# A change to a kernel

A Trainium2 kernel in raw Bass. Each change is traced through the code before it is run; then its result is given, and at the end why.

## The inputs

From the reference program:

~~~python
kernel_name = 'mk_xattn_seq_d4_seqx_r8_01e98c'
~~~

The reference program's inputs, by name, type and shape:

~~~text
x: float32 [16, 128, 256]
ctx_1024: float32 [16, 128, 128]
pos_1xS: int32 [1, 128]
mask_BxS_ik0: int32 [16, 128]
mask_BxS2_bk0: bool [16, 128]
L0_xattn_W_mem: float32 [256, 128]
L0_xattn_W_gate: float32 [256, 512]
L0_xattn_b_gate: float32 [256]
L0_xattn_norm_w: float32 [256]
L1_xattn_ln_in_w: float32 [256]
L1_xattn_ln_post_attn_w: float32 [256]
L1_xattn_ln_post_cross_w: float32 [256]
L1_xattn_v_qkv: float32 [256, 768]
L1_xattn_l_qkv: float32 [256, 768]
L1_xattn_v_dense: float32 [256, 256]
L1_xattn_l_dense: float32 [256, 256]
L1_xattn_cq_w: float32 [256, 128]
L1_xattn_ckv_w: float32 [128, 256]
L1_xattn_cdense_w: float32 [128, 256]
L1_xattn_v_gate: float32 [256, 688]
L1_xattn_v_up: float32 [256, 688]
L1_xattn_v_down: float32 [688, 256]
L1_xattn_l_gate: float32 [256, 688]
L1_xattn_l_up: float32 [256, 688]
L1_xattn_l_down: float32 [688, 256]
L2_xattn_ln_q_g: float32 [256]
L2_xattn_ln_q_b: float32 [256]
L2_xattn_Wq: float32 [256, 1024]
L2_xattn_Wkv: float32 [128, 2048]
L2_xattn_Wo: float32 [1024, 256]
L2_xattn_attn_gate: float32 [1]
L2_xattn_ln_ff_g: float32 [256]
L2_xattn_ln_ff_b: float32 [256]
L2_xattn_W1: float32 [256, 1024]
L2_xattn_W2: float32 [1024, 256]
L2_xattn_ff_gate: float32 [1]
L3_xattn_ln_q_g: float32 [256]
L3_xattn_ln_q_b: float32 [256]
L3_xattn_Wq: float32 [256, 1024]
L3_xattn_Wkv: float32 [128, 2048]
L3_xattn_Wo: float32 [1024, 256]
L3_xattn_attn_gate: float32 [1]
L3_xattn_ln_ff_g: float32 [256]
L3_xattn_ln_ff_b: float32 [256]
L3_xattn_W1: float32 [256, 1024]
L3_xattn_W2: float32 [1024, 256]
L3_xattn_ff_gate: float32 [1]
~~~

## The kernel

This version passes the check below. Parts that the changes do not touch are left out, as marked.

~~~python
from contextlib import ExitStack
import numpy as np
# ... lines 3 to 8 stand in the diff
ALU = mybir.AluOpType
ACT = mybir.ActivationFunctionType
AX_X = mybir.AxisListType.X
P = 128
B = 16
D = 256
DC = D // P
ROWS = 2
UNITS = 2
ITERS = B // (ROWS * UNITS)
TOK = ROWS * P
BANKS = 8
BANK = 512
HEADS = 16
# ... lines 23 to 27 left out
INNER = HEADS * HD2
IC = INNER // P
EXPERTS = 2
FF1 = 688
F1C = -(-FF1 // P)
FF2 = 1024
F2C = FF2 // P
# ... lines 35 to 38 left out
P_RING = 4
# ... lines 40 to 42 left out
def layout(parts):
    table, at = {}, 0
# ... lines 45 to 48 left out
W0, W0_COLS = layout([("mem", 1, D), ("gate", 2 * DC, D)])
W1A, W1A_COLS = layout([("qkv0", DC, 3 * D), ("qkv1", DC, 3 * D), ("dense0", DC, D), ("dense1", DC, D),
                        ("cq", DC, P), ("ckv", 1, 2 * P), ("cdense", 1, D)])
W1B, W1B_COLS = layout([("gate0", DC, F1C * P), ("up0", DC, F1C * P), ("gate1", DC, F1C * P),
                        ("up1", DC, F1C * P), ("down0", F1C, D), ("down1", F1C, D)])
# ... lines 54 to 60 stand in the diff
def here(*steps):
    return [(s, 0) for s in steps]
def ahead(*steps):
    return [(s, 1) for s in steps]
def attention(streams):
# ... lines 66 to 77 left out
def weave(slots, *sides):
    filled = [list(slot) for slot in slots]
    for steps, first, last in sides:
        n = last - first + 1
        for i, s in enumerate(steps):
            if s[0]:
                filled[first + i * n // len(steps)].append(s)
    return [s for slot in filled for s in slot]
def pre_memory(u):
    return [(k, u) for k in ("memT", "mem", "score0", "turn0", "mix0")]
def pre_self(u):
    return [("xvT", u), ("xlT", u), ("qk", u, 0), ("qk", u, 1), ("kT", u), ("v1", u), ("qT", u)] + spreads("self", u)
def spreads(kind, u):
    return [("spread", kind, u, b, half) for b in range(ROWS) for half in range(2)]
# ... lines 92 to 101 stand in the diff
        return [s for s in first[0:1] + second[0:1] + first[1:3] + second[1:2] + first[3:] + second[2:] if s[0]]
    return half(A_, here(*pre_memory(B_))) + half(B_, ahead(*norms) + ahead(*pre))
def steps_self(norms, pre):
    n = ROWS * GROUPS
    sides = []
    for u in range(UNITS):
        keys = spreads("cross", u)
        for slot, steps in ((0, [("ck", u), ("cv", u), ("mask", u, 0), keys[0]]), (1, [keys[1], ("maskedT", u, 0)]),
                            (2, [("mask", u, 1)]), (3, [keys[2], ("maskedT", u, 1)]),
                            (4, [("dense", u), ("norm_cross", u)]), (5, [("scale", "cross", u), keys[3]]),
                            (6, [("nT", u)]), (7, [("cq", u)])):
# ... lines 113 to 121 left out
def steps_mlp1(norms, pre):
    def hidden(u):
        return [(k, u, e, j) for e in range(EXPERTS) for j in range(F1C // 2) for k in ("gate1", "up1")]
    h = len(hidden(A_))
    return weave([here(s) for s in hidden(A_) + hidden(B_) + [("down", A_), ("down", B_)]],
# ... lines 127 to 133 stand in the diff
        return [("oT2", u, b, j) for b in range(ROWS) for j in range(2)] + [("wo", u), ("end", u)]
    n = ROWS * GROUPS
    return weave(attention([("media", A_), ("media", B_)]),
                 (here(*pre_attn2(B_)), 0, n - 2),
                 (here(*tail(A_)), n + SKEW_O, n + SKEW_O + 2),
# ... lines 139 to 141 left out
def steps_ff2(norms, pre):
    def hidden(u):
        return [("w1", u, j) for j in range(F2C // 2)]
    h = F2C // 2
    return weave([here(s) for s in hidden(A_) + hidden(B_) + [("w2", A_), ("w2", B_)]],
# ... lines 147 to 153 stand in the diff
EVENTS = {
    "memT": "mm copied", "mem": "mm copied", "score0": "mm max exp", "turn0": "mm copied",
    "mix0": "mm rinv normed", "mixT": "mm copied", "gate0": "mm biased",
    "out0": "tanh gated fused stats aggr square mean eps rstd",
    "norm_self": "stats aggr square mean eps pow rstd", "norm_mlp": "stats aggr square mean eps pow rstd",
    "norm_cross": "stats aggr square mean eps rstd", "norm_q": "stats aggr eps rstd",
# ... lines 160 to 172 stand in the diff
        self.index = index
        self.layer, self.weave, norm, pre = PLAN[index]
        self.norms = [(f"norm_{norm}", u) for u in range(UNITS)] + [("scale", norm, u) for u in range(UNITS)] if norm else []
        self.pre = pre(A_)
        body = self.body = self.weave(self.norms, self.pre)
# ... lines 178 to 189 stand in the diff
        kind = step[0]
        before = PRIME.get((kind, event), 0) + self.base.get(kind, 0)
        return it * self.of_kind[kind] + (before + self.place[step] + 1)
    def earlier(self, step, n):
        same = sorted((s for s in self.place if s[0] == step[0]), key=self.place.get)
        at = self.place[step] - n
        return same[at % len(same)], -(at // len(same))
PHASES = []
for _i in range(len(PLAN)):
    PHASES.append(Phase(_i, PHASES[-1].after if PHASES else {}))
# ... lines 200 to 217 stand in the diff
                sems[kind, e] = ctx.enter_context(nc.semaphore(f"{kind}_{e}"))
        def sem(name):
            return ctx.enter_context(nc.semaphore(name))
        consts_in = sem("consts_in")
        weights_att = sem("weights_att")
        weights_ff = sem("weights_ff")
        x_in = [sem(f"x_in{u}") for u in range(UNITS)]
        xT_in = [sem(f"xT_in{u}") for u in range(UNITS)]
        ctx_in = [sem(f"ctx_in{u}") for u in range(UNITS)]
        setup_v = sem("setup_vector")
        setup_p = sem("setup_pool")
        setup_pe = sem("setup_tensor")
        setup_a = sem("setup_scalar")
        zeroed = sem("zeroed")
        primed = sem("primed")
# ... lines 233 to 247 stand in the diff
        rinv = sb("rinv", [P, 2, QUAD])
        rsum0 = sb("rsum0", [P, UNITS, ROWS])
        rinv0 = sb("rinv0", [P, UNITS, ROWS])
        stats = sb("stats", [P, UNITS, ROWS, 6])
        aggr = sb("aggr", [P, UNITS, ROWS, 2])
# ... lines 253 to 264 left out
        vec = sb("vec", [P, DC * 11])
# ... lines 266 to 279 left out
        def rot_of(u, b):
            both_ = (hT[u][:, 2048:3072], xn[u][:, :, :, :].rearrange("p b e d -> p (b e d)"))[b]
            return both_[:, 0:BANK], both_[:, BANK:2 * BANK]
        def qk_of(u, b):
            return o[u][:, b * BANK:(b + 1) * BANK]
# ... lines 285 to 290 stand in the diff
            w = head_width(kind) + 1
            at = ROWS * HEADS * (HD1 + 1) if kind == "cross" else 0
            return v[u][:, at:at + ROWS * HEADS * w].rearrange("p (b h w) -> p b h w", b=ROWS, h=HEADS)
        class View:
            pass
        views = []
        for u in range(UNITS):
# ... lines 298 to 300 left out
            w.oT1 = h[:, 512:1536].rearrange("p (b e c t) -> p b e c t", b=ROWS, e=EXPERTS, c=DC)
            w.cqT = h[:, 1536:1792]
            w.coT = h[:, 1792:2048]
            w.qT2 = h[:, 0:IC * TOK].rearrange("p (m t) -> p m t", m=IC)
# ... lines 305 to 310 stand in the diff
            w.k2 = kbd[u][:, :].rearrange("p (m b s t) -> p m b s t", m=IC, b=ROWS, s=2)
            w.x0 = o[u][:, 0:512].rearrange("p (b d) -> p b d", b=ROWS)
            w.mix = o[u][:, 512:1024].rearrange("p (b d) -> p b d", b=ROWS)
            w.z = o[u][:, 1024:1536].rearrange("p (b d) -> p b d", b=ROWS)
            w.fused = o[u][:, 1536:2048].rearrange("p (b d) -> p b d", b=ROWS)
# ... lines 316 to 320 left out
        def out_of(kind, u, b, g):
            w = head_width(kind)
            at = {"self": b * D, "cross": 512 + b * P, "media": b * INNER}[kind] + (1024 if kind != "media" else 0)
            return o[u][:, at + g * QUAD * w:at + (g + 1) * QUAD * w].rearrange("p (h w) -> p h w", w=w)
        def rows(it, u):
            return bass.ds(it * (UNITS * ROWS) + u * ROWS, ROWS)
        def row(it, u, b):
# ... lines 328 to 333 stand in the diff
            return [s for s in ph.own if s[0] in LAST and s[1] == u][0]
        def run(eng, stages, ready=None):
            for ph in PHASES:
                if ready:
# ... lines 338 to 350 left out
        ATT_LOADS = {1: 1, 3: 2, 5: 3}
        FF_LOADS = {0: 1, 2: 2, 4: 3, 6: 4}
# ... lines 353 to 355 left out
        def _(sp):
            for dst, src in ((rope_tab, "rope_tab"), (token, "token"), (pos_i, "pos"), (tt, "tt"), (media, "media"),
                             (gates, "gates"), (ident, "ident"), (causal, "causal"), (head_rows, "head_rows"),
                             (vec, "vec"), (rows0, "rows0")):
                sp.dma_start(dst[:, :] if len(dst.shape) == 2 else dst[:, :, :], dram[src]).then_inc(consts_in, 16)
            sp.dma_start(w_ff[:, 0:W0_COLS], dram["w0"]).then_inc(weights_ff, 16)
            sp.dma_start(w_att[:, 0:W1A_COLS], dram["w1a"]).then_inc(weights_att, 16)
            for (kind, event), n in PRIME.items():
                if n:
                    sp.sem_inc(sems[kind, event], n)
            sp.sem_inc(primed, 1)
            def load_ctx(ph, it, u, reader):
                wait(sp, ph, it, reader, "mm", back=1)
                sp.dma_start(ctxT[u][:, :].rearrange("p (b t) -> p b t", b=ROWS),
                             dram["ctxT"][:, rows(it, u), :]).then_inc(ctx_in[u], 16)
            def ended(ph):
                wait(sp, ph, ITERS - 1, ("end", B_), "done")
            for ph in PHASES:
                if ph.index == 0:
                    with sp.Fori(0, ITERS) as it:
                        for u in range(UNITS):
                            wait(sp, ph, it, ("gate0", u), "mm", back=1)
# ... lines 378 to 380 left out
                            wait(sp, ph, it, ("out0", u), "fused", back=1)
                            sp.dma_start(views[u].x0, dram["x"][:, rows(it, u), :]).then_inc(x_in[u], 16)
                if ph.index == 1:
                    for u in range(UNITS):
                        wait(sp, PHASES[0], ITERS - 1, ("mem", u), "mm")
                        load_ctx(ph, 0, u, ("cv", u))
                    ended(PHASES[0])
                    sp.dma_start(w_ff[:, 0:W1B_COLS], dram["w1b"]).then_inc(weights_ff, 16)
# ... lines 389 to 392 left out
                    sp.dma_start(w_att[:, 0:W2A_COLS], dram["w2a"]).then_inc(weights_att, 16)
                if ph.index in (3, 5):
                    reader = lambda u: ("v2", u, ROWS - 1, 1)
                    for u in range(UNITS):
                        before, last = (PHASES[1], ("cv", u)) if ph.index == 3 else (PHASES[3], reader(u))
                        wait(sp, before, ITERS - 1, last, "mm")
                        load_ctx(ph, 0, u, reader(u))
                    ended(PHASES[ph.index - 1])
                    sp.dma_start(w_ff[:, 0:W2B_COLS], dram["w2b" if ph.index == 3 else "w3b"])\
                      .then_inc(weights_ff, 16)
# ... lines 403 to 405 left out
                    if ph.index == 3:
                        ended(ph)
                        sp.dma_start(w_att[:, 0:W2A_COLS], dram["w3a"]).then_inc(weights_att, 16)
                if ph.index == 6:
                    with sp.Fori(0, ITERS) as it:
                        for u in range(UNITS):
                            wait(sp, ph, it, ("end", u), "done")
                            sp.dma_start(out[:, rows(it, u), :], x_all[:, rows(it, u), :]).then_inc(out_done, 16)
            sp.wait_ge(out_done, 16 * ITERS * UNITS)
        @block.tensor
# ... lines 416 to 421 stand in the diff
                bank = ps[dst_of]
                for i, src in enumerate(blocks):
                    t = pe.transpose(bank[:, i * P:(i + 1) * P], src, ident[:])
                done(t, s)
# ... lines 426 to 432 left out
            def mem(ph, it, s, bank):
# ... lines 434 to 438 left out
            def score0(ph, it, s, bank):
# ... lines 440 to 442 left out
                wait(pe, ph, it, ("memT", u), "copied")
# ... lines 444 to 451 left out
            def mix0(ph, it, s, bank):
                u = s[1]
                wait(pe, ph, it, ("turn0", u), "copied")
                wait(pe, ph, it, ("mem", u), "copied")
# ... lines 456 to 462 left out
            def gate0(ph, it, s, bank):
                u = s[1]
                wg = weight(w_ff, W0, "gate")
                wait(pe, ph, it, ("mixT", u), "copied")
# ... lines 467 to 471 left out
            def expertT(ph, it, s, bank):
                u, e = s[1], 0 if s[0] == "xvT" else 1
                wait(pe, ph, it, ("scale", "self" if ph.index == 1 else "mlp", u), "xn")
                turn(s, ph.bank[s], [xn[u][:, b, e, c * P:(c + 1) * P] for c in range(DC) for b in range(ROWS)])
            def qk(ph, it, s, bank):
                u, b = s[1:]
                wait(pe, ph, it, ("xvT", u), "copied")
                wait(pe, ph, it, ("xlT", u), "copied")
# ... lines 480 to 484 left out
            def v1(ph, it, s, bank):
# ... lines 486 to 492 left out
            def qkT(ph, it, s, bank):
                u, at = s[1], 0 if s[0] == "qT" else D
                wait(pe, ph, it, ("qk", u, ROWS - 1), "sum")
                turn(s, ph.bank[s], [qk_of(u, b)[:, at + c * P:at + (c + 1) * P] for b in range(ROWS) for c in range(DC)])
            def scores(ph, it, s, bank):
                kind, u, b, g = s[1:]
                w = views[u]
                heads = slice(g * QUAD, (g + 1) * QUAD)
                if kind == "self":
                    wait(pe, ph, it, ("qT", u), "copied")
                    wait(pe, ph, it, ("spread", kind, u, b, g // 2), "done")
                    mm(bank[:, :], ident16[:, :], causal16[:, :].unsqueeze(1).broadcast_to([P, QUAD, P]), True, False)
                    t = mm(bank[:, :], w.qT1[:, b, g // 2, :], w.k1[:, b, heads, :], False, True)
                elif kind == "cross":
                    wait(pe, ph, it, ("cq", u), "copied")
                    wait(pe, ph, it, ("spread", kind, u, b, g // 2), "done")
                    t = mm(bank[:, :], w.cqT[:, b * P:(b + 1) * P], w.k1[:, b, heads, :], True, True)
                else:
                    wait(pe, ph, it, ("q2", u, g), "copied")
                    wait(pe, ph, it, ("k2", u, g), "copied")
# ... lines 513 to 519 left out
            def turn_p(ph, it, s, bank):
                wait(pe, ph, it, ("scores",) + s[1:], "exp")
                turn(s, ph.bank[s], [p_ring[ph.place[s] % P_RING][:, j * P:(j + 1) * P] for j in range(QUAD)])
            def values(ph, it, s, bank):
                kind, u, b, g = s[1:]
                wait(pe, ph, it, ("turn",) + s[1:], "copied")
                if (b, g) == (0, 0):
                    wait(pe, ph, it, {"self": ("v1", u), "cross": ("cv", u), "media": ("v2", u, ROWS - 1, 1)}[kind], "copied")
# ... lines 528 to 532 left out
            def maskedT(ph, it, s, bank):
                u, b = s[1:]
                wait(pe, ph, it, ("mask", u, b), "done")
                turn(s, ph.bank[s], [xn[u][:, b, e, c * P:(c + 1) * P] for e in range(EXPERTS) for c in range(DC)])
            def dense(ph, it, s, bank):
                u = s[1]
                for b in range(ROWS):
                    wait(pe, ph, it, ("maskedT", u, b), "copied")
# ... lines 541 to 545 left out
            def nT(ph, it, s, bank):
                u = s[1]
                wait(pe, ph, it, ("scale", {1: "cross", 3: "q", 5: "q", 4: "ff", 6: "ff"}[ph.index], u), "xn")
                turn(s, ph.bank[s], [xn[u][:, b, 0, c * P:(c + 1) * P] for c in range(DC) for b in range(ROWS)])
            def cq(ph, it, s, bank):
                u = s[1]
                wait(pe, ph, it, ("nT", u), "copied")
# ... lines 553 to 555 left out
            def ctx_here(ph, it, u):
                pe.wait_ge(ctx_in[u], it * 16 + 16 * (CTX_BEFORE[ph.index] + 1))
            def ck(ph, it, s, bank):
# ... lines 559 to 561 left out
            def cv(ph, it, s, bank):
# ... lines 563 to 567 left out
            def coT(ph, it, s, bank):
                u = s[1]
                wait(pe, ph, it, ("values", "cross", u, ROWS - 1, GROUPS - 1), "normed")
                turn(s, ph.bank[s], [o[u][:, 1536 + b * P:1536 + (b + 1) * P] for b in range(ROWS)])
            def cdense(ph, it, s, bank):
                u = s[1]
                wait(pe, ph, it, ("coT", u), "copied")
# ... lines 575 to 578 left out
            def hidden1(ph, it, s, bank):
                u, e, j = s[1:]
                wait(pe, ph, it, ("xvT" if e == 0 else "xlT", u), "copied")
# ... lines 582 to 588 left out
            def down(ph, it, s, bank):
                u = s[1]
                wait(pe, ph, it, ("up1", u, EXPERTS - 1, F1C // 2 - 1), "h")
                for b in range(ROWS):
                    for e in range(EXPERTS):
                        for f in range(F1C):
                            t = mm(bank[:, b * D:(b + 1) * D], views[u].h1[:, e, f, b * P:(b + 1) * P],
                                   weight(w_ff, W1B, f"down{e}")[:, f, :], e + f == 0, e == 1 and f == F1C - 1)
# ... lines 597 to 608 stand in the diff
                if j == 0:
                    ctx_here(ph, it, u)
                for k in range(2):
                    m = 2 * j + k
                    t = mm(bank[:, k * TOK:(k + 1) * TOK], weight(w_att, W2A, "kv")[:, 0, m * P:(m + 1) * P],
                           ctxT[u][:, :], True, True)
                done(t, s)
            def v2(ph, it, s, bank):
                u, b, j = s[1:]
                at = INNER + j * BANK
                done(mm(bank[:, :], ctxT[u][:, b * P:(b + 1) * P], weight(w_att, W2A, "kv")[:, 0, at:at + BANK],
                        True, True), s)
            def oT2(ph, it, s, bank):
                u, b, j = s[1:]
                wait(pe, ph, it, ("values", "media", u, b, GROUPS - 1), "normed")
# ... lines 624 to 655 stand in the diff
            pe.wait_ge(setup_v, 5)
            pe.matmul(ps[0][:, 0:2 * HD1], pos_hot, rope_tab[:], start=True, stop=True).then_inc(setup_pe, 1)
            pe.wait_ge(setup_v, VECTOR_SETUP)
            pe.wait_ge(primed, 1)
            holder = {}
            def job(ph, it, s):
                k = ph.bank[s]
                if k in holder:
# ... lines 664 to 666 left out
                    wait(pe, p, when, held, EMPTIED[held[0]])
# ... lines 668 to 671 left out
            def apart(ph, it, s):
                if s not in ph.bank:
                    return
                if s in ph.prologue and it == 0 and s == [t for t in ph.prologue if t in ph.bank][0]:
                    if ph.index in ATT_LOADS:
                        pe.wait_ge(weights_att, 16 * ATT_LOADS[ph.index])
                        pe.wait_ge(zeroed, 1 if ph.index == 1 else 2)
                    else:
                        pe.wait_ge(weights_ff, 16 * FF_LOADS[ph.index])
                job(ph, it, s)
            for ph in PHASES:
                for p, when, s in between(ph):
                    apart(p, when, s)
                for k, (p, when, s) in holder.items():
# ... lines 686 to 689 left out
                    wait(pe, p, when, s, EMPTIED[s[0]])
# ... lines 691 to 700 left out
        def _(dve):
            def done(ins, s, event):
                ins.then_inc(sems[s[0], event], 1)
            def copy(ph, it, s, dst, src):
                wait(dve, ph, it, s, "mm")
                done(dve.tensor_copy(dst, src), s, "copied")
            def mem(ph, it, s, bank):
# ... lines 708 to 721 left out
            def gate0(ph, it, s, bank):
# ... lines 723 to 725 left out
            def spread(ph, it, s, of):
# ... lines 727 to 736 left out
            def out0(ph, it, s, bank):
# ... lines 738 to 746 left out
                wait(dve, ph, it, s, "fused")
                spread(ph, it, s, lambda b: w.fused[:, b, :])
            def norm(ph, it, s, bank):
                u = s[1]
                if s[0] == "norm_cross":
                    wait(dve, ph, it, ("dense", u), "added")
                else:
                    wait(dve, PHASES[ph.index - 1], it, ("end", u), "done")
                spread(ph, it, s, lambda b: x_all[:, row(it, u, b), :])
            def scale(ph, it, s, bank):
                which, u = s[1:]
                wait(dve, ph, it, ("norm_" + which, u), "rstd")
                if which == "mlp":
                    wait(dve, ph, it, ("xlT", u), "mm", back=1)
# ... lines 761 to 767 stand in the diff
                        for e in range(EXPERTS):
                            t = dve.tensor_scalar(xn[u][:, b, e:e + 1, :], x_b, rstd[:, u, b, e:e + 1], None, ALU.mult)
                    elif which == "cross":
                        t = dve.tensor_scalar(xn[u][:, b, 0:1, :], x_b, rstd[:, u, b, 0:1], None, ALU.mult)
# ... lines 772 to 775 left out
            def qk(ph, it, s, bank):
# ... lines 777 to 789 left out
            def scores(ph, it, s, bank):
# ... lines 791 to 795 left out
            def values(ph, it, s, bank):
                kind, u, b, g = s[1:]
# ... lines 798 to 806 left out
            def dense(ph, it, s, bank):
# ... lines 808 to 810 left out
                done(dve.tensor_tensor(x_u, bank[:, :].rearrange("p (b d) -> p b d", b=ROWS), x_u, ALU.add), s, "added")
            def up1(ph, it, s, bank):
                u, e, j = s[1:]
                wait(dve, ph, it, ("gate1", u, e, j), "silu")
# ... lines 815 to 817 left out
            def k2(ph, it, s, bank):
                u, j = s[1:]
                wait(dve, ph, it, s, "mm")
                for h in range(2):
                    part = slice(h * HD2, (h + 1) * HD2)
# ... lines 823 to 828 stand in the diff
                if ph.index == 0:
                    wait(dve, ph, it, ("out0", u), "rstd")
                    for b in range(ROWS):
                        t = dve.scalar_tensor_tensor(out=x_all[:, row(it, u, b), :], in0=views[u].fused[:, b:b + 1, :],
# ... lines 833 to 840 left out
                else:
                    n = {("wo", 2): 0, ("w2", 2): 1, ("wo", 3): 2, ("w2", 3): 3}[job[0], ph.layer]
                    t = dve.scalar_tensor_tensor(out=x_u, in0=r, scalar=tgates[:, n:n + 1], in1=x_u,
                                                 op0=ALU.mult, op1=ALU.add)
# ... lines 845 to 851 stand in the diff
            dve.tensor_scalar(pos_f[:, 1, :], pos_f[:, 0, :], 0.0, float(P), ALU.is_lt, ALU.mult).then_inc(setup_v, 1)
            dve.wait_ge(setup_v, 2)
            dve.tensor_tensor(pos_f[:, 0, :], pos_f[:, 0, :], pos_f[:, 1, :], ALU.add).then_inc(setup_v, 1)
            dve.wait_ge(setup_v, 3)
# ... lines 856 to 877 left out
            def ready(ph):
                if ph.index in (1, 3):
                    dve.wait_ge(zeroed, 1 if ph.index == 1 else 2)
            run(dve, stages, ready)
        @block.scalar
        def _(act):
            def done(ins, s, event):
                ins.then_inc(sems[s[0], event], 1)
            def copy(ph, it, s, dst, src, scale=1.0, event="copied", func=ACT.Copy):
                wait(act, ph, it, s, "mm")
                done(act.activation(dst, src, func, scale=scale), s, event)
            def memT(ph, it, s, bank):
                copy(ph, it, s, views[s[1]].memT, bank[:, :].rearrange("p (c t) -> p c t", c=DC), D ** -0.5)
            def score0(ph, it, s, bank):
                u = s[1]
                wait(act, ph, it, s, "max")
                for b in range(ROWS):
                    t = act.activation(p_ring[u][:, b * P:(b + 1) * P], bank[:, b * P:(b + 1) * P], ACT.Exp,
                                       bias=nmax[:, u, b:b + 1], accum_out=rsum0[:, u, b:b + 1])
# ... lines 897 to 901 left out
            def out0(ph, it, s, bank):
                w = views[s[1]]
                wait(act, ph, it, ("gate0", s[1]), "biased")
                done(act.activation(w.z, w.z, ACT.Tanh, scale=0.5), s, "tanh")
            def expertT(ph, it, s, bank):
                u, e = s[1], 0 if s[0] == "xvT" else 1
                at = VEC["self_w" if ph.index == 1 else "mlp_w"]
                wait(act, ph, it, s, "mm")
                for c in range(DC):
                    t = act.activation(xT[u][:, e, c, :], bank[:, c * TOK:(c + 1) * TOK], ACT.Copy,
                                       scale=vec[:, at + c:at + c + 1])
                done(t, s, "copied")
            def v1(ph, it, s, bank):
                copy(ph, it, s, v_view("self", s[1])[:, :, :, 0:HD1],
                     bank[:, :].rearrange("p (b h d) -> p b h d", b=ROWS, h=HEADS))
            def qT(ph, it, s, bank):
                copy(ph, it, s, views[s[1]].qT1, bank[:, :].rearrange("p (b c t) -> p b c t", b=ROWS, c=DC), HD1 ** -0.5)
            def scores(ph, it, s, bank):
                i = ph.place[s]
                wait(act, ph, it, s, "max")
                before, back = ph.earlier(("turn",) + s[1:], P_RING)
                wait(act, ph, it, before, "copied", back)
                for j in range(QUAD):
                    part = slice(j * P, (j + 1) * P)
                    t = act.activation(p_ring[i % P_RING][:, part], bank[:, part], ACT.Exp,
                                       bias=nmax[:, i % P_RING, j:j + 1])
                done(t, s, "exp")
            def kT(ph, it, s, bank):
                wait(act, ph, it, spreads("self", s[1])[-1], "done", back=1)
                copy(ph, it, s, views[s[1]].k_flat, bank[:, :], event="flat")
            def ck(ph, it, s, bank):
                wait(act, ph, it, spreads("cross", s[1])[-1], "done", back=1)
                copy(ph, it, s, views[s[1]].ck_flat, bank[:, 0:TOK], event="flat")
            def maskedT(ph, it, s, bank):
                u, b = s[1:]
                copy(ph, it, s, views[u].oT1[:, b, :, :, :],
                     bank[:, :].rearrange("p (e c t) -> p e c t", e=EXPERTS, c=DC))
            def nT(ph, it, s, bank):
# ... lines 940 to 955 stand in the diff
                copy(ph, it, s, v_view("cross", s[1])[:, :, :, 0:HDC],
                     bank[:, 0:TOK].rearrange("p (b h d) -> p b h d", b=ROWS, h=HEADS))
            def coT(ph, it, s, bank):
                copy(ph, it, s, views[s[1]].coT, bank[:, 0:TOK])
            def gate1(ph, it, s, bank):
                before, back = ph.earlier(s, 2)
                wait(act, ph, it, ("up1",) + before[1:], "h", back)
                copy(ph, it, s, silu[ph.place[s] % 2], bank[:, :], event="silu", func=ACT.Silu)
            def q2(ph, it, s, bank):
                u, j = s[1:]
                copy(ph, it, s, views[u].qT2[:, 2 * j:2 * j + 2, :], bank[:, :].rearrange("p (m t) -> p m t", m=2),
                     HD2 ** -0.5)
            def v2(ph, it, s, bank):
                u, b, j = s[1:]
                copy(ph, it, s, v_view("media", u)[:, b, j * 8:(j + 1) * 8, 0:HD2],
# ... lines 971 to 984 stand in the diff
            act.wait_ge(primed, 1)
            def ready(ph):
                if ph.index in (1, 3):
                    act.wait_ge(zeroed, 1 if ph.index == 1 else 2)
            run(act, stages, ready)
        @block.gpsimd
        def _(pool):
            def done(ins, s, event):
                ins.then_inc(sems[s[0], event], 1)
            def to_rstd(ph, it, s, bank):
# ... lines 995 to 1015 left out
            def qk(ph, it, s, bank):
                u, b = s[1:]
                wait(pool, ph, it, s, "halves")
                done(pool.tensor_tensor(qk_of(u, b), *rot_of(u, b), ALU.add), s, "sum")
            def mask(ph, it, s, bank):
                u, b = s[1:]
                wait(pool, ph, it, ("values", "self", u, b, GROUPS - 1), "normed")
# ... lines 1023 to 1026 left out
            def spread_keys(ph, it, s, bank):
                kind, u, b, half = s[1:]
                w = views[u]
                wait(pool, ph, it, ({"self": "kT", "cross": "ck"}[kind], u), "flat")
                if (b, half) == (0, 0):
                    other, back = ("cross", 1) if kind == "self" else ("self", 0)
                    wait(pool, ph, it, ("scores", other, u, ROWS - 1, GROUPS - 1), "exp", back)
                n = HEADS // 2
                if kind == "self":
                    src, rows_of = w.k_flat[:, (2 * b + half) * P:(2 * b + half + 1) * P], head_rows[:, 0:n]
                else:
# ... lines 1038 to 1044 stand in the diff
            def ready(ph):
                if ph.index == 0:
                    for u in range(UNITS):
                        for kind in ("self", "cross"):
                            t = pool.memset(v_view(kind, u)[:, :, :, head_width(kind)], 1.0)
                    t.then_inc(zeroed, 1)
                if ph.index == 3:
                    wait(pool, PHASES[1], ITERS - 1, ("end", B_), "done")
# ... lines 1053 to 1063 left out
def wide(w, cols):
    return np.concatenate([w, np.zeros((w.shape[0], cols - w.shape[1]), w.dtype)], axis=1)
def kernel(**inputs):
# ... lines 1067 to 1105 left out
    part = np.arange(P)[:, None]
# ... lines 1107 to 1118 left out
~~~

## The check

Each version is built for the chip and then run in the instruction-level simulator with its race detector on. The run must end, and the outputs must be finite and agree with the reference within bounds. A version can fail by a data race, a semaphore race, a deadlock, NaN or inf, wrong values, a read of memory that it has not written, or a refusal by the build. The simulator fills memory that was never written with NaN and refuses most reads of bytes that still belong to an earlier tile.

## Change 1, to the kernel above

~~~diff
--- before.py
+++ after.py
@@ -3,6 +3,7 @@
 import concourse.bass as bass
 from concourse import mybir
 F32 = mybir.dt.float32
+F32R = mybir.dt.float32r
 BF16 = mybir.dt.bfloat16
 I32 = mybir.dt.int32
 U8 = mybir.dt.uint8
@@ -54,7 +55,8 @@
 W2A, W2A_COLS = layout([("q", DC, INNER), ("kv", 1, 2 * INNER), ("o", IC, D)])
 W2B, W2B_COLS = layout([("w1", DC, FF2), ("w2", F2C, D)])
 WA_COLS = max(W1A_COLS, W2A_COLS)
-WF_COLS = max(W0_COLS, W1B_COLS, W2B_COLS)
+WF_COLS = max(W0_COLS, W1B_COLS, 2 * W2B_COLS) + DC * BANK
+PIECE = 512
 VEC = {n: DC * i for i, n in enumerate(
     ["self_w", "cross_w", "mlp_w", "q_g2", "q_b2", "ff_g2", "ff_b2", "q_g3", "q_b3", "ff_g3", "ff_b3"])}
 A_, B_ = range(UNITS)
@@ -92,10 +94,10 @@
 def pre_mlp1(u):
     return [("xvT", u), ("xlT", u)]
 def pre_attn2(u):
-    return ([("nT", u)] + [("k2", u, j) for j in range(IC // 2)]
+    return ([("nT2", u)] + [("k2", u, j) for j in range(IC // 2)]
             + [("v2", u, b, j) for b in range(ROWS) for j in range(2)] + [("q2", u, j) for j in range(IC // 2)])
 def pre_ff2(u):
-    return [("nT", u)]
+    return [("nT2", u)]
 def steps_memory(norms, pre):
     def half(u, first):
         second = here(("mixT", u), ("gate0", u), ("out0", u), ("end", u))
@@ -127,7 +129,7 @@
                  (here(*pre_mlp1(B_)), 0, h - 4),
                  (ahead(*norms), h, h + 2),
                  (ahead(*pre), 2 * h, 2 * h + 1),
-                 (here(("end", A_)), 2 * h + 1, 2 * h + 1),
+                 (here(("end", A_)), 2 * h, 2 * h),
                  (here(("end", B_)), 2 * h + 1, 2 * h + 1))
 def steps_attn2(norms, pre):
     def tail(u):
@@ -147,7 +149,7 @@
                  (here(*pre_ff2(B_)), 0, 0),
                  (ahead(*norms), 1, h - 1),
                  (ahead(*pre), 2 * h - 1, 2 * h + 1),
-                 (here(("end", A_), ("end", B_)), 2 * h + 1, 2 * h + 1))
+                 (here(("end", A_), ("end", B_)), 2 * h, 2 * h + 1))
 PLAN = [(0, steps_memory, None, pre_memory), (1, steps_self, "self", pre_self),
         (1, steps_mlp1, "mlp", pre_mlp1), (2, steps_attn2, "q", pre_attn2),
         (2, steps_ff2, "ff", pre_ff2), (3, steps_attn2, "q", pre_attn2), (3, steps_ff2, "ff", pre_ff2)]
@@ -160,13 +162,14 @@
     "norm_ff": "stats aggr eps rstd", "scale": "xn", "spread": "done",
     "xvT": "mm copied", "xlT": "mm copied", "qk": "mm halves sum", "v1": "mm copied", "qT": "mm copied",
     "kT": "mm flat", "scores": "mm max exp", "turn": "mm copied", "values": "mm rinv normed",
-    "mask": "done", "maskedT": "mm copied", "dense": "mm added", "nT": "mm copied", "cq": "mm copied", "ck": "mm flat",
+    "mask": "done", "maskedT": "mm copied", "dense": "mm added", "nT": "mm copied",
+    "nT2": "mm wide hi lo", "round": "done", "split": "lo hi", "cq": "mm copied", "ck": "mm flat",
     "cv": "mm copied", "coT": "mm copied", "cdense": "mm", "gate1": "mm silu", "up1": "mm h",
-    "down": "mm", "q2": "mm copied", "k2": "mm copied", "v2": "mm copied", "oT2": "mm copied",
-    "wo": "mm", "w1": "mm gelu", "w2": "mm", "end": "done",
+    "down": "mm", "q2": "mm copied", "k2": "mm copied", "v2": "mm copied", "oT2": "mm hi lo",
+    "wo": "mm", "w1": "mm gelu hi lo", "w2": "mm", "end": "done",
 }
 EVENTS = {kind: events.split() for kind, events in EVENTS.items()}
-EMPTIED = {k: e[-1] for k, e in EVENTS.items()} | {"qk": "halves"}
+EMPTIED = {k: e[-1] for k, e in EVENTS.items()} | {"qk": "halves", "nT2": "wide", "w1": "gelu"}
 LAST = {"cdense", "down", "wo", "w2"}
 class Phase:
     def __init__(self, index, before):
@@ -178,12 +181,22 @@
         self.prologue = [s for s, early in body if early]
         self.own = [s for s, early in body if not early]
         self.of_kind, self.place = {}, {}
+        self.once = [("w", i) for i in range(W2B_COLS // PIECE)] if index in (4, 6) else []
+        if index in (3, 5):
+            self.once = [(name, i) for name in ("q", "o") for i in range(4)]
         for s in self.prologue + self.own:
             n = self.of_kind.get(s[0], 0)
             self.place[s] = n
             self.of_kind[s[0]] = n + 1
         self.base = dict(before)
         self.after = {k: before.get(k, 0) + ITERS * self.of_kind.get(k, 0) for k in {*before, *self.of_kind}}
+        for kind in ("round", "split"):
+            for i, piece in enumerate(self.once):
+                self.place[(kind,) + piece] = i
+            self.of_kind[kind] = 0
+            self.after[kind] = before.get(kind, 0) + len(self.once)
+        rounds, splits = ([(kind,) + piece for piece in self.once] for kind in ("round", "split"))
+        self.once = rounds[0:1] + [s for pair in zip(rounds[1:] + [None], splits) for s in pair if s]
         jobs = [s for s, _ in body if "mm" in EVENTS[s[0]]]
         self.bank = {s: i % BANKS for i, s in enumerate(jobs)}
     def count(self, step, event, it):
@@ -200,18 +213,36 @@
 def between(ph):
     if ph is PHASES[0]:
         return [(ph, 0, s) for s in ph.norms + ph.pre]
-    old = PHASES[ph.index - 1] if ph else PHASES[-1]
-    return [(ph, 0, s) if early else (old, ITERS - 1, s)
-            for s, early in (old.weave(ph.norms, ph.pre) if ph else old.weave([], []))]
+    if ph is None:
+        return [(PHASES[-1], ITERS - 1, s) for s, _ in PHASES[-1].weave([], [])]
+    old = PHASES[ph.index - 1]
+    steps = [(ph, 0, s) if early else (old, ITERS - 1, s) for s, early in old.weave(ph.norms, ph.pre)]
+    if ph.index == 3:
+        q, o = ([(ph, 0, s) for s in ph.once if s[1] == name] for name in "qo")
+        at = steps.index((ph, 0, ("q2", A_, 0)))
+        return steps[:at] + q + steps[at:] + o
+    until = steps.index((ph, 0, ("q2", A_, 0))) if ph.index == 5 else len(steps)
+    out, done = [], 0
+    for i, s in enumerate(steps):
+        n = min(len(ph.once), -(-len(ph.once) * (i + 1) // until))
+        out += [(ph, 0, t) for t in ph.once[done:n]] + [s]
+        done = n
+    return out
 PRIME = {(k, EMPTIED[k]): max(ph.of_kind.get(k, 0) for ph in PHASES) for k in EVENTS}
 for _k in LAST:
     del PRIME[_k, "mm"]
-for _k, _e in (("cv", "mm"), ("v2", "mm"), ("mem", "mm"), ("gate0", "mm"), ("out0", "fused"), ("qk", "sum"), ("nT", "mm"), ("xlT", "mm")):
+for _k, _e in (("cv", "mm"), ("v2", "mm"), ("mem", "mm"), ("gate0", "mm"), ("out0", "fused"), ("qk", "sum"), ("nT2", "mm"), ("nT", "mm"), ("xlT", "mm")):
     PRIME[_k, _e] = max(ph.of_kind.get(_k, 0) for ph in PHASES)
 def build(nc, dram, out):
     with ExitStack() as ctx:
         def sb(name, shape, dt=F32):
             return ctx.enter_context(nc.sbuf_tensor(name, shape, dt))
+        twins = {}
+        def sb_twin(name, shape):
+            with nc.sbuf_tensor(name, shape, F32) as buf:
+                pass
+            twins[name] = ctx.enter_context(nc.sbuf_tensor(f"{name}_rounded", shape, F32R))
+            return buf
         sems = {}
         for kind, events in EVENTS.items():
             for e in events:
@@ -233,15 +264,15 @@
         out_done = sem("out_done")
         settled = {n: sem(f"settled_{n}") for n in ("vector", "tensor")}
         x_all = sb("x_all", [P, B, D])
-        w_att = sb("w_att", [P, WA_COLS])
-        w_ff = sb("w_ff", [P, WF_COLS])
+        w_att = sb_twin("w_att", [P, WA_COLS])
+        w_ff = sb_twin("w_ff", [P, WF_COLS])
         ctxT = [sb(f"ctxT{u}", [P, TOK]) for u in range(UNITS)]
-        xn = [sb(f"xn{u}", [P, ROWS, EXPERTS, D]) for u in range(UNITS)]
-        xT = [sb(f"xT{u}", [P, EXPERTS, DC, TOK]) for u in range(UNITS)]
-        hT = [sb(f"hT{u}", [P, EXPERTS * F1C * TOK]) for u in range(UNITS)]
+        xn = [sb_twin(f"xn{u}", [P, ROWS, EXPERTS, D]) for u in range(UNITS)]
+        xT = [sb_twin(f"xT{u}", [P, EXPERTS, DC, TOK]) for u in range(UNITS)]
+        hT = [sb_twin(f"hT{u}", [P, EXPERTS * F1C * TOK]) for u in range(UNITS)]
         kbd = [sb(f"kbd{u}", [P, IC * ROWS * 2 * P]) for u in range(UNITS)]
         v = [sb(f"v{u}", [P, ROWS * HEADS * (HD2 + 1)]) for u in range(UNITS)]
-        o = [sb(f"o{u}", [P, ROWS * INNER]) for u in range(UNITS)]
+        o = [sb_twin(f"o{u}", [P, ROWS * INNER]) for u in range(UNITS)]
         p_ring = [sb(f"p{i}", [P, BANK]) for i in range(P_RING)]
         pT_ring = [sb(f"pT{i}", [P, BANK]) for i in range(PT_RING)]
         nmax = sb("nmax", [P, P_RING, QUAD])
@@ -285,6 +316,22 @@
         def weight(buf, table, name):
             at, chunks, width = table[name]
             return buf[:, at:at + chunks * width].rearrange("p (c n) -> p c n", c=chunks)
+        def rounded(ap):
+            return bass.AP(twins[ap.tensor.name], ap.offset, ap.ap)
+        def piece(s):
+            name, i = s[1:]
+            part = slice(i * PIECE, (i + 1) * PIECE)
+            if name == "w":
+                return w_ff[:, part], w_ff[:, W2B_COLS:][:, part]
+            if name == "o":
+                return w_att[:, W2A["o"][0]:][:, part], o_low[:, part]
+            return w_att[:, part], q_low(i // 2)[:, (i % 2) * PIECE:(i % 2 + 1) * PIECE]
+        ff_low = w_ff[:, W2B_COLS:2 * W2B_COLS]
+        o_low = w_ff[:, 2 * W2B_COLS:2 * W2B_COLS + IC * D]
+        def q_low(c):
+            return hT[c][:, IC * TOK:IC * TOK + INNER]
+        def x_low(u, c):
+            return xn[u][:, c, 1, :]
         def head_width(kind):
             return {"self": HD1, "cross": HDC, "media": HD2}[kind]
         def v_view(kind, u):
@@ -305,6 +352,7 @@
             w.oT2 = w.qT2
             w.h1 = h[:, :].rearrange("p (e f t) -> p e f t", e=EXPERTS, f=F1C)
             w.h2 = h[:, 0:F2C * TOK].rearrange("p (f t) -> p f t", f=F2C)
+            w.h2_low = o[u][:, :].rearrange("p (f t) -> p f t", f=F2C)
             w.k_flat = h[:, 512:1024]
             w.ck_flat = h[:, 2048:2304]
             w.k1 = kbd[u][:, :].rearrange("p (b h t) -> p b h t", b=ROWS, h=HEADS)
@@ -328,6 +376,9 @@
             return bass.ds(it * (UNITS * ROWS) + (u * ROWS + b), 1)
         def wait(eng, ph, it, step, event, back=0):
             eng.wait_ge(sems[step[0], event], ph.count(step, event, it - back))
+        def wait_split(eng, ph, name, i):
+            s = ("split", name, i)
+            eng.wait_ge(sems["split", "hi"], PRIME["split", "hi"] + ph.base.get("split", 0) + ph.place[s] + 1)
         def settle(eng, name):
             eng.sem_inc(settled[name], 1)
         def final(ph, u):
@@ -416,6 +467,10 @@
         def _(pe):
             def mm(dst, lhsT, rhs, first, last):
                 return pe.matmul(dst, lhsT, rhs, start=first, stop=last)
+            def mm3(dst, lhsT, rhs, first, last):
+                mm(dst, rounded(lhsT[0]), rounded(rhs[0]), first, False)
+                mm(dst, rounded(lhsT[0]), rounded(rhs[1]), False, False)
+                return mm(dst, rounded(lhsT[1]), rounded(rhs[0]), False, last)
             def done(ins, s):
                 ins.then_inc(sems[s[0], "mm"], 1)
             def turn(s, dst_of, blocks):
@@ -597,12 +652,15 @@
                 done(t, s)
             def q2(ph, it, s, bank):
                 u, j = s[1:]
-                wait(pe, ph, it, ("nT", u), "copied")
+                wait(pe, ph, it, ("nT2", u), "lo")
+                if j == 0:
+                    wait_split(pe, ph, "q", 3)
                 for k in range(2):
-                    m = 2 * j + k
+                    part = slice((2 * j + k) * P, (2 * j + k + 1) * P)
                     for c in range(DC):
-                        t = mm(bank[:, k * TOK:(k + 1) * TOK], weight(w_att, W2A, "q")[:, c, m * P:(m + 1) * P],
-                               xT[u][:, 0, c, :], c == 0, c == DC - 1)
+                        t = mm3(bank[:, k * TOK:(k + 1) * TOK],
+                                (weight(w_att, W2A, "q")[:, c, part], q_low(c)[:, part]),
+                                (xT[u][:, 0, c, :], x_low(u, c)), c == 0, c == DC - 1)
                 done(t, s)
             def k2(ph, it, s, bank):
                 u, j = s[1:]
@@ -624,32 +682,41 @@
                 turn(s, ph.bank[s], [o[u][:, b * INNER + m * P:b * INNER + (m + 1) * P] for m in range(4 * j, 4 * j + 4)])
             def wo(ph, it, s, bank):
                 u = s[1]
-                wait(pe, ph, it, ("oT2", u, ROWS - 1, 1), "copied")
+                wait(pe, ph, it, ("oT2", u, ROWS - 1, 1), "lo")
+                wait_split(pe, ph, "o", 3)
                 for b in range(ROWS):
                     for m in range(IC):
-                        t = mm(bank[:, b * D:(b + 1) * D], views[u].oT2[:, m, b * P:(b + 1) * P],
-                               weight(w_att, W2A, "o")[:, m, :], m == 0, m == IC - 1)
+                        low = b * INNER + m * P
+                        t = mm3(bank[:, b * D:(b + 1) * D],
+                                (views[u].oT2[:, m, b * P:(b + 1) * P], o[u][:, low:low + P]),
+                                (weight(w_att, W2A, "o")[:, m, :], o_low[:, m * D:(m + 1) * D]), m == 0, m == IC - 1)
                 done(t, s)
             def w1(ph, it, s, bank):
                 u, j = s[1:]
-                wait(pe, ph, it, ("nT", u), "copied")
+                wait(pe, ph, it, ("nT2", u), "lo")
+                if j == 0:
+                    wait_split(pe, ph, "w", 3)
                 for k in range(2):
-                    f = 2 * j + k
+                    part = slice((2 * j + k) * P, (2 * j + k + 1) * P)
                     for c in range(DC):
-                        t = mm(bank[:, k * TOK:(k + 1) * TOK], weight(w_ff, W2B, "w1")[:, c, f * P:(f + 1) * P],
-                               xT[u][:, 0, c, :], c == 0, c == DC - 1)
+                        t = mm3(bank[:, k * TOK:(k + 1) * TOK],
+                                (weight(w_ff, W2B, "w1")[:, c, part], weight(ff_low, W2B, "w1")[:, c, part]),
+                                (xT[u][:, 0, c, :], x_low(u, c)), c == 0, c == DC - 1)
                 done(t, s)
             def w2(ph, it, s, bank):
                 u = s[1]
-                wait(pe, ph, it, ("w1", u, F2C // 2 - 1), "gelu")
+                wait(pe, ph, it, ("w1", u, F2C // 2 - 1), "lo")
+                wait_split(pe, ph, "w", 7)
                 for b in range(ROWS):
                     for f in range(F2C):
-                        t = mm(bank[:, b * D:(b + 1) * D], views[u].h2[:, f, b * P:(b + 1) * P],
-                               weight(w_ff, W2B, "w2")[:, f, :], f == 0, f == F2C - 1)
+                        part = slice(b * P, (b + 1) * P)
+                        t = mm3(bank[:, b * D:(b + 1) * D], (views[u].h2[:, f, part], views[u].h2_low[:, f, part]),
+                                (weight(w_ff, W2B, "w2")[:, f, :], weight(ff_low, W2B, "w2")[:, f, :]),
+                                f == 0, f == F2C - 1)
                 done(t, s)
             stages = dict(memT=memT, mem=mem, score0=score0, turn0=turn0, mix0=mix0, mixT=mixT, gate0=gate0,
                           xvT=expertT, xlT=expertT, qk=qk, v1=v1, qT=qkT, kT=qkT, scores=scores, turn=turn_p,
-                          values=values, maskedT=maskedT, dense=dense, nT=nT, cq=cq, ck=ck, cv=cv, coT=coT,
+                          values=values, maskedT=maskedT, dense=dense, nT=nT, nT2=nT, cq=cq, ck=ck, cv=cv, coT=coT,
                           cdense=cdense, gate1=hidden1, up1=hidden1, down=down, q2=q2, k2=k2, v2=v2, oT2=oT2,
                           wo=wo, w1=w1, w2=w2)
             pe.wait_ge(consts_in, 16 * 11)
@@ -761,7 +828,7 @@
                 elif which == "cross":
                     wait(dve, ph, it, ("maskedT", u, ROWS - 1), "mm")
                 else:
-                    wait(dve, ph, it, ("nT", u), "mm", back=1)
+                    wait(dve, ph, it, ("nT" if which == "self" else "nT2", u), "mm", back=1)
                 for b in range(ROWS):
                     x_b = x_all[:, row(it, u, b), :]
                     if which in ("self", "mlp"):
@@ -823,6 +890,28 @@
                     t = dve.tensor_copy(views[u].k2[part, 2 * j:2 * j + 2, :, h, :],
                                         bank[part, :].rearrange("p (m b t) -> p m b t", m=2, b=ROWS))
                 done(t, s, "copied")
+            def split(ph, it, s, bank):
+                high, low = piece(s)
+                wait(dve, ph, it, ("round",) + s[1:], "done")
+                done(dve.tensor_tensor(rounded(low), high, rounded(low), ALU.subtract), s, "lo")
+            def nT2(ph, it, s, bank):
+                u = s[1]
+                wait(dve, ph, it, s, "hi")
+                low = xn[u][:, :, 1, :]
+                done(dve.tensor_tensor(rounded(low), low, rounded(xT[u][:, 0, :, :]), ALU.subtract), s, "lo")
+            def oT2(ph, it, s, bank):
+                u, b, j = s[1:]
+                low = o[u][:, b * INNER + j * BANK:b * INNER + (j + 1) * BANK].rearrange("p (m t) -> p m t", m=4)
+                wait(dve, ph, it, s, "hi")
+                done(dve.tensor_tensor(rounded(low), bank[:, :].rearrange("p (m t) -> p m t", m=4),
+                                       rounded(views[u].oT2[:, 4 * j:4 * j + 4, b * P:(b + 1) * P]), ALU.subtract), s, "lo")
+            def w1(ph, it, s, bank):
+                u, j = s[1:]
+                high, low = (h[:, 2 * j:2 * j + 2, :] for h in (views[u].h2, views[u].h2_low))
+                wait(dve, ph, it, s, "gelu")
+                done(dve.tensor_copy(rounded(high), low), s, "hi")
+                wait(dve, ph, it, s, "hi")
+                done(dve.tensor_tensor(rounded(low), low, rounded(high), ALU.subtract), s, "lo")
             def end(ph, it, s, bank):
                 u = s[1]
                 x_u = x_all[:, rows(it, u), :]
@@ -845,7 +934,8 @@
                 done(t, s, "done")
             stages = dict(mem=mem, score0=score0, mix0=mix0, gate0=gate0, out0=out0, norm_self=norm, norm_cross=norm,
                           norm_mlp=norm, norm_q=norm, norm_ff=norm, scale=scale, qk=qk, scores=scores, turn=turn,
-                          values=values, dense=dense, up1=up1, k2=k2, end=end)
+                          values=values, dense=dense, up1=up1, k2=k2, end=end, split=split, nT2=nT2,
+                          oT2=oT2, w1=w1)
             dve.wait_ge(consts_in, 16 * 11)
             dve.tensor_copy(pos_f[:, 0, :], pos_i[:, :]).then_inc(setup_v, 1)
             dve.wait_ge(setup_v, 1)
@@ -940,16 +1030,21 @@
                 u = s[1]
                 wait(act, ph, it, s, "mm")
                 for c in range(DC):
-                    if ph.index == 1:
-                        at = VEC["cross_w"] + c
-                        t = act.activation(xT[u][:, 0, c, :], bank[:, c * TOK:(c + 1) * TOK], ACT.Copy,
-                                           scale=vec[:, at:at + 1])
-                    else:
-                        name = "q" if ph.index in (3, 5) else "ff"
-                        g, a = (VEC[f"{name}_{x}{ph.layer}"] + c for x in "gb")
-                        t = act.activation(xT[u][:, 0, c, :], bank[:, c * TOK:(c + 1) * TOK], ACT.Identity,
-                                           scale=vec[:, g:g + 1], bias=vec[:, a:a + 1])
+                    at = VEC["cross_w"] + c
+                    t = act.activation(xT[u][:, 0, c, :], bank[:, c * TOK:(c + 1) * TOK], ACT.Copy,
+                                       scale=vec[:, at:at + 1])
                 done(t, s, "copied")
+            def nT2(ph, it, s, bank):
+                u = s[1]
+                name = "q" if ph.index in (3, 5) else "ff"
+                wait(act, ph, it, s, "mm")
+                for c in range(DC):
+                    g, a = (VEC[f"{name}_{x}{ph.layer}"] + c for x in "gb")
+                    t = act.activation(x_low(u, c), bank[:, c * TOK:(c + 1) * TOK], ACT.Identity,
+                                       scale=vec[:, g:g + 1], bias=vec[:, a:a + 1])
+                done(t, s, "wide")
+                wait(act, ph, it, s, "wide")
+                done(act.activation(rounded(xT[u][:, 0, :, :]), xn[u][:, :, 1, :], ACT.Copy), s, "hi")
             def cq(ph, it, s, bank):
                 copy(ph, it, s, views[s[1]].cqT, bank[:, 0:TOK], HDC ** -0.5)
             def cv(ph, it, s, bank):
@@ -971,14 +1066,14 @@
                      bank[:, :].rearrange("p (h d) -> p h d", d=HD2))
             def oT2(ph, it, s, bank):
                 u, b, j = s[1:]
-                copy(ph, it, s, views[u].oT2[:, 4 * j:4 * j + 4, b * P:(b + 1) * P],
-                     bank[:, :].rearrange("p (m t) -> p m t", m=4))
+                copy(ph, it, s, rounded(views[u].oT2[:, 4 * j:4 * j + 4, b * P:(b + 1) * P]),
+                     bank[:, :].rearrange("p (m t) -> p m t", m=4), event="hi")
             def w1(ph, it, s, bank):
                 u, j = s[1:]
-                copy(ph, it, s, views[u].h2[:, 2 * j:2 * j + 2, :], bank[:, :].rearrange("p (f t) -> p f t", f=2),
+                copy(ph, it, s, views[u].h2_low[:, 2 * j:2 * j + 2, :], bank[:, :].rearrange("p (f t) -> p f t", f=2),
                      event="gelu", func=ACT.Gelu)
             stages = dict(memT=memT, score0=score0, turn0=turn0, mixT=mixT, out0=out0, xvT=expertT, xlT=expertT,
-                          v1=v1, qT=qT, kT=kT, ck=ck, scores=scores, maskedT=maskedT, nT=nT, cq=cq, cv=cv, coT=coT, gate1=gate1,
+                          v1=v1, qT=qT, kT=kT, ck=ck, scores=scores, maskedT=maskedT, nT=nT, nT2=nT2, cq=cq, cv=cv, coT=coT, gate1=gate1,
                           q2=q2, v2=v2, oT2=oT2, w1=w1)
             act.wait_ge(consts_in, 16 * 11)
             act.activation(tgates[:, :], gates[:, :], ACT.Tanh).then_inc(setup_a, 1)
@@ -1038,7 +1133,20 @@
                     src, rows_of = w.ck_flat[:, b * P:(b + 1) * P], head_rows[:, (half + 1) * n:(half + 2) * n]
                 done(pool.tensor_tensor(w.k1[:, b, half * n:(half + 1) * n, :], src.unsqueeze(1).broadcast_to([P, n, P]),
                                         rows_of.unsqueeze(2).broadcast_to([P, n, P]), ALU.mult), s, "done")
-            stages = dict(spread=spread_keys, out0=to_rstd, norm_self=to_rstd, norm_mlp=to_rstd,
+            def round_piece(ph, it, s, bank):
+                high, low = piece(s)
+                if ph.index in ATT_LOADS:
+                    pool.wait_ge(weights_att, 16 * ATT_LOADS[ph.index])
+                else:
+                    pool.wait_ge(weights_ff, 16 * FF_LOADS[ph.index])
+                if ph.index == 3:
+                    wait(pool, PHASES[2], ITERS - 1, ("down", s[2] // 2 if s[1] == "q" else B_), "mm")
+                done(pool.tensor_copy(rounded(low), high), s, "done")
+            def split(ph, it, s, bank):
+                high, _ = piece(s)
+                wait(pool, ph, it, s, "lo")
+                done(pool.tensor_copy(rounded(high), high), s, "hi")
+            stages = dict(round=round_piece, split=split, spread=spread_keys, out0=to_rstd, norm_self=to_rstd, norm_mlp=to_rstd,
                           norm_cross=to_rstd, norm_q=to_rstd, norm_ff=to_rstd, qk=qk, mask=mask)
             pool.wait_ge(setup_v, VECTOR_SETUP)
             pool.wait_ge(primed, 1)
~~~

### Trace

1. Hunks in order.
   - F32R is added. `WF_COLS` becomes `max(W0_COLS, W1B_COLS, 2 * W2B_COLS) + DC * BANK`, and `PIECE = 512`.
   - The layer-norm turn becomes kind `nT2`. `end` steps move to slot 2h in `steps_mlp1` and `steps_ff2`.
   - New events are `nT2`, `round`, `split`, and hi/lo for `oT2` and `w1`. `EMPTIED` is adjusted.
   - `Phase.once`, `between` and PRIME change.
   - `sb_twin` gives w_att, w_ff, xn, xT, hT and o an F32R twin.
   - The named low halves are `ff_low`, `o_low`, `q_low`, `x_low` and `h2_low`.
   - PE gets `mm3` for q2, wo, w1 and w2.
   - DVE gets split, nT2, oT2 and w1. ACT gets nT2, with changed oT2 and w1. Pool gets round and split.

2. Sizes. `oT1` and `qT2` fit IC = 8, INNER = 1024, TOK = 256. W2A is 2048 + 2048 + 2048 = 6144 columns, with o at 4096. W2B is 2048 + 2048 = 4096. W1B is 4·1536 + 2·1536 = 9216. So WF_COLS = 9216 + 1024 = 10240. `o_low` covers 8192 to 10240, which ends exactly at the end. `ff_low` is 4096 to 8192. `q_low` is hT[c] 2048 to 3072, and hT has 3072 columns. The w pieces number 4096/512 = 8, and q and o have four each. All are in bounds.

3. Space. w_ff grows from 9216 to 10240 columns, 4096 bytes per partition. The twins take the bytes just released by the closed `with`, so they add none. Several buffers and PT_RING are in left-out lines, so the total cannot be formed.

4. Semaphore counts of `round` and `split`. of_kind is 0, so PRIME is 0 and `it * 0` drops out. Phase 3 has base 0, places 0..7. Phase 4 has base 8, phase 5 base 16, phase 6 base 24. The order is r0, r1, s0, r2, s1, ..., s7. Filtering by "q" and "o" in phase 3 keeps r and s ascending, so each count names its own piece. `wait_split(..., "q", 3)` in phase 3 asks 4, and "o" 3 asks 8. In phase 4 "w" 3 asks 12 and "w" 7 asks 16. All are reached.

5. Does one piece split correctly? Pool: `tensor_copy(rounded(low), high)` then done. DVE waits done and writes `high - rounded(low)` into low, signalling lo. Pool waits lo, then rounds high in place and signals hi. The three accesses to high form a chain. PE waits hi of the last piece, and the earlier pieces were chained in order by Pool's own waits on each lo. High plus low keeps the value.

6. Can `q_low` or `o_low` overwrite live data? In phase 3 hT still holds h1 and w_ff up to 9216 holds down weights. The line `("down", s[2] // 2 if s[1] == "q" else B_)` waits for down A before hT[0], for down B before hT[1] and before `o_low`. Matmuls complete in program order per the Trainium skill's TensorE page, so down B covers A. For phase 5, Pool waits weights_att 48, whose load follows `ended(ph)` of phase 3. During phase 4, h2 uses hT 0:2048 and `ff_low` stops at 8192. For phases 4 and 6 the loads follow ended phases 2 and 4, the last readers of 4096:8192. These close.

7. Is the splitting finished before the reader, without a cycle? In `between(3)`, h = 12, slots 24 and 25 hold down A and down B. The 13 pre steps spread 7 and 6, so q2 falls in slot 25 after down B. Pool's wait on down B is for a PE instruction issued before q2's wait. In phase 5 `until` is the index of q2 A 0, so all 16 round and split steps precede it. At i = until − 1, n = 16. In phases 4 and 6 the last step flushes the rest before the loop; PE's w1 is later than Pool's and DVE's copies of the list. No cycle appears here.

8. `nT2`. ACT waits mm, writes `x_low` (xn e = 1), signals wide, waits wide, writes rounded xT and signals hi. DVE waits hi and subtracts in place, signalling lo. PE q2 and w1 wait lo. Is `x_low` overwritten while an earlier q2 reads it? The next nT2 mm is issued after that unit's q2 or w1 on PE, so its completion proves the reads over. Phase 2's xlT reads of e = 1 are also earlier on PE. The scale branch for q and ff lies partly in left-out lines. nT2's transpose reads e = 0 only. The bank is freed on wide, after the only reads of it.

9. PRIME for nT2: wide 2, mm 2, hi and lo 0. Phase 3, it 0, back = 1 gives −2 + 2 + place + 1 = 1 or 2, met by the primed value. In that first trip xn e = 0 was last read by xvT. DVE's scale follows up1 steps whose mm is after xvT on PE, so ordering stands.

10. `oT2`. ACT writes rounded hi from the bank. DVE after hi reads the bank, subtracts and writes o at b·1024 + j·512, exactly the four blocks just transposed. hi implies mm, so PE has finished reading them. The bank is freed on lo, so ACT and DVE never meet there. wo reads block m at b·INNER + m·P, the same bytes. Next-iteration `values` write o only after their own mm, issued after wo.

11. `w1`. Gelu goes into o (2048 columns, `h2_low`), DVE rounds to hT, waits its own hi, then subtracts. w2 waits lo of j = 3, and lo values come in DVE order. The next w1 for the unit follows w2 on PE. In `between(5)`, q2 A sits in slot 2h+1 (steps 9..12 of 13 over three slots), behind w2 A, so writing qT2 into hT is safe. Phase 5 values write o later still.

12. `mm3`. First carries start, last carries stop. The second half of a bank starts after the first half is complete, so cleared bits do no harm. Both operands of each product are F32R and every one was written through a twin. Each two-input DVE instruction starts at partition 0, with at most one PSUM input. Pool touches SBUF only.

13. Moved `end` steps. They come earlier on DVE than before, so holders of down and w2 banks are released sooner. nT2 is a new DVE step ahead of `end` A in `between(3)`. If its bank were down A's (index 26, bank 2), PE and DVE would wait on each other. Its index depends on left-out weave lines of attention, so this stays open and is not shown.

14. Semaphores added: 10, on about 109 event semaphores plus 18 others, against the 256 on the core, of which some are reserved.

15. Weighing: no printed line yields a fault. The riskiest new access is Pool writing `q_low` and `o_low` over h1 and down weights. It is closed by the `("down", ...)` wait. Residual risks are the space total and the bank of nT2. The forecast is a pass.

Verdict before the run: it passes the check (chance of passing: 73 in 100).

### Result

The version passed the check.

## Why change 1 passed

A near version failed with a data race:

~~~text
RaceCondition: Single-core race (core 0)
READ(hT1_rounded) without proper synchronization with prior op WRITE(hT1_rounded) which is DVE instruction #953, but this READ is only synchronized with DVE instructions through #951.
Prior Instruction I-7840 : DVE TensorTensor wait:S[round_done]>=4 out=[dt.float32r@hT1_rounded_set+2560:[[3072, 128], [1, 512]]] in=[dt.float32@w_att_set+1536:[[6144, 128], [1, 512]], dt.float32r@hT1_rounded_set+2560:[[3072, 128], [1, 512]]] op=AluOpType.subtract  update:S[split_lo]++1
[cut]
~~~

From that version to this one:

~~~diff
--- before.py
+++ after.py
@@ -219,7 +219,7 @@
     steps = [(ph, 0, s) if early else (old, ITERS - 1, s) for s, early in old.weave(ph.norms, ph.pre)]
     if ph.index == 3:
-        q = [s for s in ph.once if s[1] == "q"]
+        q, o = ([(ph, 0, s) for s in ph.once if s[1] == name] for name in "qo")
         at = steps.index((ph, 0, ("q2", A_, 0)))
-        return steps[:at] + [(ph, 0, s) for s in q] + steps[at:] + [(ph, 0, s) for s in ph.once[len(q):]]
+        return steps[:at] + q + steps[at:] + o
     until = steps.index((ph, 0, ("q2", A_, 0))) if ph.index == 5 else len(steps)
     out, done = [], 0
~~~

The fragile place is the one-time splitting of weights before phase 3. `Phase.once` staggers the steps: round q0, round q1, split q0, round q2, split q1, round q3, split q2, round o0, split q3, round o1, and so on. The q steps are therefore not a prefix, because round o0 stands before split q3.

This version selects by name: `q, o = ([(ph, 0, s) for s in ph.once if s[1] == name] for name in "qo")`. Each of the 16 steps is issued once, the eight q steps before `("q2", A_, 0)`.

The near version filtered q but took the rest as `ph.once[len(q):]`. With `len(q)` = 8, that slice starts at split q3, so split q3 was issued twice and round o0 never. The message shows a piece q3 split: it waits `round_done>=4`, reads `w_att` at 1536 and writes `hT1_rounded` at 2560 over 512 columns, which is the second half of `q_low(1)`. The repeat comes after the first split q3 on DVE and reads `q_low(1)`, which that split wrote, with no wait that covers the write. Its wait for `round_done>=4` was met by round q3, which Pool issued after waiting for lo of split q1 but not of split q3, hence "only synchronized with DVE instructions through #951" (split q1) against #953 (the first split q3). The reader is not named; by these counts it is the repeated split q3 on DVE itself.

The rule comes from the message: a read must be ordered after the prior write. The pass is a simulator result; the chip was not run.

The trace in hindsight. The forecast was right. Step 4 decided it: it wrote out the staggered order and saw that filtering by name keeps rounds and splits ascending, so each count names its own piece. It did not say outright that each step appears exactly once, which is what the near version broke. Step 5's chain and step 6's wait on `down` cover the other risks of the low halves.

One point in steps 1 and 13 is too wide: only `end` A moves to slot 2h. In `steps_mlp1` the line for `end` B is unchanged, and in `steps_ff2` the two steps spread over slots 2h and 2h + 1, so B stays in 2h + 1. The verdict does not rest on this. Step 3 left the space total open and step 13 left the bank of nT2 open, since its index rests on left-out lines; the "index 26, bank 2" is that of down A and follows from the printed weave of `steps_mlp1` (24 hidden jobs and two turns come before it). The build and run settle both: the kernel fits and no deadlock arises.

To carry over. When a staggered list of one-time steps is divided between two insertion points, write the list out and check that the parts are disjoint and together complete. A filter paired with a slice by length is safe only if the filtered items form a prefix.
